# A change to a kernel

A Trainium2 kernel in raw Bass. Each change is traced through the code before it is run; then its result is given, and at the end why.

## The inputs

From the reference program:

~~~python
kernel_name = 'mk_vit_tower_cls_d1_tok_img512_r4_3752cc'
~~~

The reference program's inputs, by name, type and shape:

~~~text
x: float32 [64, 2, 104, 104]
cls_tok: float32 [1, 1, 128]
L0_tok_gamma: float32 [10, 104, 104]
L0_tok_beta: float32 [10, 104, 104]
L0_tok_W: float32 [128, 10, 8, 8]
L0_tok_b: float32 [128]
L0_attn_Wq: float32 [64, 128]
L0_attn_Wk: float32 [64, 128]
L0_attn_Wv: float32 [128, 128]
L0_attn_Wgk1: float32 [16, 128]
L0_attn_Wgk2: float32 [64, 16]
L0_attn_bgk2: float32 [64]
L0_attn_gnorm_w: float32 [32]
L0_attn_Wg: float32 [128, 128]
L0_attn_Wo: float32 [128, 128]
L0_ffn_router_w: float32 [128, 8]
L0_ffn_w1: float32 [8, 128, 512]
L0_ffn_b1: float32 [8, 512]
L0_ffn_w2: float32 [8, 512, 128]
L0_ffn_b2: float32 [8, 128]
L0_ffn_gamma: float32 [8, 128]
L0_ffn_beta: float32 [8, 128]
~~~

## The kernel

This version passes the check below. Parts that the changes do not touch are left out, as marked.

~~~python
from contextlib import ExitStack
import numpy as np
import concourse.bass as bass
from concourse import mybir
DT = mybir.dt
ALU = mybir.AluOpType
ACT = mybir.ActivationFunctionType
AX_X = mybir.AxisListType.X
F32, F16, BF16, I32, U32 = DT.float32, DT.float16, DT.bfloat16, DT.int32, DT.uint32
BATCH, CH, SIDE, PATCH, HALF = 64, 2, 104, 8, 4
GRID = SIDE // PATCH
HGRID = GRID + 1
ROWLEN = PATCH * SIDE
NSHIFT = 5
E_DIM = 128
TOK = GRID * GRID + 1
CHUNK = TOK // 2
NTOK = BATCH * TOK
GROUP = 8
NGROUP = BATCH // GROUP
MROWS, HROWS = GROUP * GRID, GROUP * HGRID
GTOK = GROUP * TOK
PAIRS = BATCH // 2
GPAIRS = GROUP // 2
PT = 2 * TOK
PTILES = -(-PT // 128)
PREST = PT - 128 * (PTILES - 1)
PCOLS = 128 * PTILES
NH, HK, HV = 4, 16, 32
NK = NH * HK
ROWS = 4
NEXP, FF = 8, 512
FC = FF // 128
# ... lines 34 to 41 stand in the diff
REGION = NTOK + SLOT
NTILE = (2 * NTOK + NEXP * (SLOT - 1)) // SLOT
NTILE += NTILE % 2
XW = 130
PAD_ID = 2 * NTOK
LAST_TILE_LAG = 5
NBLOCK = -(-(NTILE + LAST_TILE_LAG) // XBUF)
W_SCALE = 256.0
N_CONCAT = float(CH * NSHIFT * SIDE * SIDE)
EPS_TOK, EPS_LN, EPS_GN, EPS_FFN = 1e-7, 1e-5, 1e-5, 1e-6
def const_layout():
    cols, at = {}, 0
    for name, n in (
# ... lines 55 to 57 left out
        ("tiles_k", 43), ("one_row", 128),
# ... lines 59 to 93 left out
    put("tiles_k")[:] = SLOT * np.arange(43)
    put("one_row")[:] = 1
    return c
def need(eng, sem, value):
    if not isinstance(value, int) or value > 0:
        eng.wait_ge(sem, value)
ARENA_WORDS = 30800
# ... lines 101 to 104 left out
class Chain:
# ... lines 106 to 109 left out
    def link(self, ins):
        self.n += 1
        ins.then_inc(self.sem, 1)
        self.eng.wait_ge(self.sem, self.base + self.n)
    def step(self, ins):
        self.n += 1
        ins.then_inc(self.sem, 1)
# ... lines 117 to 122 left out
def build(nc, a, out_rows):
# ... lines 124 to 126 left out
    y_dram = nc.dram_tensor("y_tokens", (2 * NTOK, E_DIM), F32, kind="Internal").ap()
    with ExitStack() as ctx:
# ... lines 129 to 133 left out
        def con(name, p=128):
            x, y = cols[name]
            return cst[0:p, x:y]
# ... lines 137 to 148 left out
        class Arena:
            def __init__(self, home=arena, at=0, end=ARENA_WORDS):
                self.home, self.at, self.end = home, at, end
            def take(self, *shape, dt=F32):
                n = int(np.prod(shape))
                words = n if dt in (F32, I32, U32) else (n + 1) // 2
                v = self.home[:, self.at:self.at + words]
                self.at += words
                assert self.at <= self.end, self.at
                if dt is not F32:
                    v = v.bitcast(dt)
                if len(shape) > 1:
                    names = " ".join(f"d{i}" for i in range(len(shape)))
                    v = v.rearrange(f"p ({names}) -> p {names}", **{f"d{i}": s for i, s in enumerate(shape)})
                return v
# ... lines 164 to 166 left out
        xm = [A0.take(CH * ROWLEN) for _ in range(2)]
        xh = [A0.take(CH * ROWLEN) for _ in range(2)]
        xmn = [A0.take(GRID, CH * PATCH, PATCH) for _ in range(2)]
        xhn = [A0.take(HGRID, CH * PATCH, PATCH) for _ in range(2)]
# ... lines 171 to 174 left out
        h_words = PAIRS * PTILES * E_DIM
        AP_ = Arena(h[:, :, :, :].rearrange("p a c n -> p (a c n)"), GPAIRS * PTILES * E_DIM, h_words)
        wn = AP_.take(NSHIFT, CH * PATCH * PATCH)
        wn2 = AP_.take(6, E_DIM)
        wgk1 = AP_.take(E_DIM)
        wgk2t = AP_.take(E_DIM)
        bc = AP_.take(E_DIM)
        bet_t, bt_t = AP_.take(NSHIFT, TOK), AP_.take(PCOLS)
        gb = [AP_.take(CH * ROWLEN) for _ in range(2)]
        b1_n = AP_.take(128)
        gbp = [AP_.take(GRID, CH * PATCH, PATCH) for _ in range(2)]
        A1 = Arena()
        xn = A1.take(PTILES, E_DIM)
        xn_t = A1.take(PT)
        e_gk = A1.take(PT)
        e_dk, l_dk, cum, grow = (A1.take(TOK) for _ in range(4))
        def two(*shape, **kw):
            return [A1.take(*shape, **kw) for _ in range(2)]
# ... lines 193 to 195 left out
        val = two(4, E_DIM)
        att = A1.take(NH, 4, CHUNK)
        k_tok = A1.take(128)
        state = A1.take(128)
        o_sq, fac = (A1.take(PT) for _ in range(2))
        o_f = A1.take(PCOLS)
        rs1 = A1.take(PAIRS * PTILES)
        bns2, mv2 = A1.take(PTILES, 6), A1.take(PTILES, 2)
        rs2, rstd2, nb2 = A1.take(PTILES), A1.take(PTILES), A1.take(PTILES)
        row = [A1.take(2, PTILES, XW) for _ in range(ROWS)]
        xn2_t = A1.take(PCOLS)
        lg, mx = A1.take(PTILES, NEXP), A1.take(PTILES, 8)
        mi = A1.take(PTILES, 8, dt=U32)
        ef, oh = A1.take(PTILES, 2), A1.take(PTILES, 2, NEXP)
        om = A1.take(PTILES + 1, NEXP, dt=BF16)
        earlier_tok, same_tile = A1.take(128, dt=BF16), A1.take(128, dt=BF16)
        base, pos, pp = A1.take(NEXP), A1.take(PTILES, NEXP), A1.take(PTILES, 2, NEXP)
        slot_f, dif, edif, den = A1.take(PTILES, 2), A1.take(PTILES), A1.take(PTILES), A1.take(PTILES)
# ... lines 214 to 220 stand in the diff
        pad_row = A1.take(2, XW)
        more, ntiles, tile_end, skip = A1.take(NEXP, 43), A1.take(NEXP), A1.take(NEXP), A1.take(NEXP)
        past, skipped, tab_f = A1.take(NEXP), A1.take(NEXP), A1.take(2)
        assert A1.at <= PHASE1_WORDS, A1.at
        A2 = Arena()
        A2.at = PHASE1_WORDS
        b2_all, gam_all, bet_all = (A2.take(NEXP, E_DIM) for _ in range(3))
        w1_hi, w1_lo = A2.take(NEXP, FF, dt=F16), A2.take(NEXP, FF, dt=F16)
        w2_sb = A2.take(NEXP, FC, E_DIM)
        w1_raw = A2.take(NEXP, FF)
        at = A2.at
        A3 = Arena()
        A3.at = at - NEXP * FF
        x_sl = [A3.take(2, XW) for _ in range(XBUF)]
        x_hi, x_lo = [A3.take(SLOT, dt=F16) for _ in range(2)], [A3.take(SLOT, dt=F16) for _ in range(2)]
        hid = [A3.take(FC, SLOT)]
        assert A3.at <= at
# ... lines 238 to 253 stand in the diff
        y_high = A4.take(NSUM * SUM_ROWS, E_DIM)
        assert A4.at <= at - NEXP * FF
        tile_tab = sb("tile_tab", [1, XBUF * NBLOCK + 1], I32)
        expert_tab = sb("expert_tab", [1, NBLOCK, 2 * XBUF], I32)
        b1_t = sb("b1_t", [128, NEXP * FC])
        ps = [ctx.enter_context(nc.psum_tensor(f"ps{i}", [128, 512], F32)) for i in range(8)]
        names = (
            "c_loaded c_rest cleared wn_loaded gam_loaded bet_loaded w_loaded small_loaded xl0 xl1 edge_done dsum_done asum_done "
            "stat_ps var_done h_out h1_stored h1_loaded ln1_stats ln1_rstd xn_ready xnt_ps xnt_sb qk_ps carry_ps g_ps v_ps "
            "l_ready scan_done e_ready g_copied g_ready v_ready qk_ready sc_ps att_ready kt_ps kt_ready "
            "st_ps state_ready o_ps sq_ready ms_ps lms_ready u_ready fac_ready o_ready ao_ps h1_ready "
            "ln2_stats ln2_rstd xn2_ready xn2t_ps xn2t_sb lg_ps om_ready dif_ready edif_ready rk_ps "
            "slots_ready rank_used lg_ready max_ready best_ready pos_ready gate_done row_copied sc0 sc1 sc2 sc3 "
# ... lines 267 to 273 stand in the diff
        S = {n: sem(n) for n in names}
        high_loaded = [sem(f"high_loaded{n}") for n in range(len(HIGH_PARTS))]
        x_loaded = [S["xl0"], S["xl1"]]
        SPARE[:] = [sem("passed")]
# ... lines 278 to 284 stand in the diff
        LOGITS = PCOLS
        RANKS = LOGITS + NEXP * PTILES
        def pairs(eng, chain, base, step):
            for p in range(PAIRS + LAST_LAG):
                def at(lag, work, *args):
                    q = p - lag
                    if 0 <= q < PAIRS:
                        work(q, q % 2, *args)
                chain.start(base)
                step(at)
                base += chain.n
            return base
        STEADY_TILES = range(2 * XBUF, NTILE // XBUF * XBUF)
        def tiles(eng, chain, base, steps, step):
            experts, loads = [], []
            def iteration(i, u, n):
                if n == 0:
                    regs = [eng.alloc_register(name=f"expert_{len(loads)}_{r}") for r in range(2 * XBUF)]
                    loads.append(regs)
                    experts[:] = [bass.RuntimeValue.of_register_unchecked(r, min_val=0, max_val=NEXP - 1) for r in regs]
                    eng.load(regs, expert_tab[0:1, bass.ds(u, 1), :].rearrange("p o e -> p (o e)"))
                def at(lag, work, *args):
                    q = i - lag
                    if not isinstance(q, int) or 0 <= q < NTILE:
                        work(q, (n - lag) % XBUF, u + (n - lag) // XBUF, experts[XBUF + n - lag], *args)
                step(at)
            for i in range(STEADY_TILES.start):
                chain.start(base)
                iteration(i, i // XBUF, i % XBUF)
                base += chain.n
            u0 = STEADY_TILES.start // XBUF
            with eng.Fori(u0, STEADY_TILES.stop // XBUF) as u:
                for n in range(XBUF):
                    chain.start(base + (XBUF * u + (n - XBUF * u0)) * steps)
                    iteration(XBUF * u + n, u, n)
                    assert chain.n == steps, chain.n
            base += steps * len(STEADY_TILES)
            for i in range(STEADY_TILES.stop, NTILE + LAST_TILE_LAG):
                chain.start(base)
                iteration(i, i // XBUF, i % XBUF)
                base += chain.n
            return base
        def pad_experts(eng, experts):
# ... lines 328 to 330 left out
            for r in regs:
                first = bass.RuntimeValue.of_register_unchecked(r, min_val=0, max_val=NEXP * REGION - SLOT)
                eng.dma_start(xs_dram[bass.ds(first, SLOT), :].rearrange("(p s) w -> p (s w)", s=2),
                              pad_row.rearrange("p s w -> p (s w)")).then_inc(S["pad_gone"], 16)
        def expert_sync(sp):
            sp.wait_ge(S["y_full"], PAIRS)
            sp.dma_start(w1_raw, a["L0_ffn_w1"].rearrange("e d f -> d e f")).then_inc(S["w1_loaded"], 16)
            for e in range(NEXP):
                sp.dma_start(w2_sb[:, e], a["L0_ffn_w2"][e].rearrange("(c f) n -> f c n", c=FC)).then_inc(S["fw_loaded"], 16)
            for dst, name in ((b2_all, "L0_ffn_b2"), (gam_all, "L0_ffn_gamma"), (bet_all, "L0_ffn_beta")):
                src = a[name].rearrange("(o e) n -> o e n", o=1).to_broadcast([128, NEXP, E_DIM])
                sp.dma_start(dst, src).then_inc(S["fw_loaded"], 16)
            sp.wait_ge(S["pad_ready"], 2)
            sp.dma_start(xs_dram[NEXP * REGION:NEXP * REGION + SLOT, :].rearrange("(s p) w -> p s w", s=2), pad_row)\
              .then_inc(S["pad_stored"], 16)
            sp.wait_ge(S["pad_stored"], 16)
            with sp.Fori(0, PAIRS) as p:
                sp.wait_ge(S["h1_ready"], p + 1)
                full = 128 * (PTILES - 1)
                sp.dma_start(h1_dram[bass.ds(p * PT, full), :].rearrange("(c r) n -> r c n", r=128),
                             h[:, bass.ds(p, 1), 0:PTILES - 1, :].rearrange("p o c n -> p (o c) n")).then_inc(S["h1_stored"], 16)
                sp.dma_start(h1_dram[bass.ds(p * PT + full, PREST), :],
                             h[0:PREST, bass.ds(p, 1), PTILES - 1, :].rearrange("p o n -> p (o n)")).then_inc(S["h1_stored"], 16)
            pad_experts(sp, range(0, NEXP // 2))
            sp.wait_ge(S["tab_ready"], 1)
            sp.wait_ge(S["w1_split"], NEXP)
            for sc in scattered:
                sp.wait_ge(sc, 32 * PTILES * PAIRS // ROWS)
            sp.wait_ge(S["pad_gone"], 16 * NEXP)
            def load(i, n):
                need(sp, S["y_ready"], i - XBUF + 1)
                r = sp.value_load(tile_tab[0:1, bass.ds(i, 1)], min_val=0, max_val=NEXP * REGION)
                sp.dma_start(x_sl[n], xs_dram[bass.ds(r, SLOT), :].rearrange("(s p) w -> p s w", s=2))\
                  .then_inc(x_sl_loaded[n], 16)
            for n in range(XBUF):
                load(n, n)
            sp.wait_ge(S["h1_stored"], 32 * PAIRS)
            sp.dma_start(h1_rows, h1_dram.rearrange("(p j) n -> p (j n)", p=128)).then_inc(S["h1_loaded"], 16)
            with sp.Fori(1, NTILE // XBUF) as u:
                for n in range(XBUF):
                    load(XBUF * u + n, n)
# ... lines 372 to 384 stand in the diff
        def out_rows_of(c):
            return h1_rows[:, SUM_ROWS * E_DIM * c:SUM_ROWS * E_DIM * (c + 1)].rearrange("p (j n) -> p j n", n=E_DIM)
        def half_rows(eng, g, par, b):
            img = a["x"][bass.ds(g * GROUP + b, 1)]
# ... lines 389 to 391 left out
        def edge_rows(eng, g, par):
            edge = HALF * SIDE
            imgs = a["x"][bass.ds(g * GROUP, GROUP)]
# ... lines 395 to 400 left out
        def _(sp):
            part = cols["causal"][0]
            sp.dma_start(cst[:, 0:part], a["consts"][:, 0:part]).then_inc(S["c_loaded"], 16)
            def main_rows(g, par, b):
                img = a["x"][bass.ds(g * GROUP + b, 1)]
# ... lines 406 to 423 left out
            def load_group(g, par):
                need(sp, S["xmn_done"], g - 1)
                need(sp, S["xhn_done"], g - 1)
# ... lines 427 to 437 left out
        def _(pool):
# ... lines 439 to 449 left out
            def after(name, pair, each=1, part=1):
                if pair < PAIRS:
                    pool.wait_ge(S[name], each * pair + part)
            def scatter(p, n):
# ... lines 454 to 456 left out
                for t in range(PTILES):
                    rows = 128 if t < PTILES - 1 else PREST
                    for k in range(2):
# ... lines 460 to 462 left out
                            after("max_ready", p + 1)
                        elif (t, k) == (1, 1):
                            after("om_ready", p + 1)
                        elif (t, k) == (2, 0):
# ... lines 467 to 474 stand in the diff
            pool.wait_ge(S["base_ready"], 1)
            pool.memset(pad_row[:, :, 0:129], 0.0).then_inc(S["pad_ready"], 1)
            pool.memset(pad_row[:, :, 129:130], float(PAD_ID)).then_inc(S["pad_ready"], 1)
            for p in range(PAIRS):
                scatter(p, p % ROWS)
            pool.wait_ge(S["fw_loaded"], 16 * (NEXP + 3))
            pool.wait_ge(S["pad_gone"], 16 * NEXP)
            def with_bias(i, n, u, e):
                pool.wait_ge(x_sl_loaded[n], 16 * u + 16)
                need(pool, S["t_ready"], i - 1)
                apart(pool)
                b2 = b2_all[:, bass.ds(e, 1), :].to_broadcast([128, 2, E_DIM])
                pool.tensor_tensor(x_b2[n % 2], x_sl[n][:, :, 0:E_DIM], b2, ALU.add).then_inc(S["xb_ready"], 1)
            def scatter_y(i, n, u, e):
                pool.wait_ge(S["y_ready"], i + 1)
# ... lines 490 to 507 stand in the diff
            def patch_transposes(k, flat, done):
                pe.wait_ge(S[flat], 1)
                for j in range(GRID):
                    ins = pe.transpose(ps[2 + 2 * k + j // 7][:, 65 * (j % 7):65 * (j % 7) + 65],
# ... lines 512 to 547 left out
            def transpose_fill(g, par, k):
                if k == 0:
                    pe.wait_ge(S["xmn_done"], g + 1)
                if k == 4:
                    pe.wait_ge(S["xhn_done"], g + 1)
                    pe.wait_ge(S["xen_done"], g + 1)
                need(pe, S["tr_free"], 8 * g + k - 3)
# ... lines 555 to 557 left out
                ins.then_inc(S["tr_full"], 1)
            def y_tiles(g, par, k):
                if k == 0:
                    pe.wait_ge(S["tr_free"], 8 * g + 8)
                for j in range(2 * k, 2 * k + 2):
# ... lines 563 to 572 left out
                    if t == PTILES - 1:
                        ins.then_inc(S["y_full"], 1)
# ... lines 575 to 616 left out
            def front_transpose(p, par):
                if p == 1:
                    pe.wait_ge(S["h_added"], PAIRS)
# ... lines 620 to 693 left out
            def mean_squares(p, par):
                pe.wait_ge(S["sq_ready"], p + 1)
                need(pe, S["h1_ready"], p)
                pe.matmul(ps[5][:, 0:PT], con("meanv"), o_sq, start=True, stop=True).then_inc(S["ms_ps"], 1)
# ... lines 698 to 703 left out
            def route_transpose(p, par):
                pe.wait_ge(S["xn2_ready"], PTILES * p + PTILES)
                need(pe, S["rank_used"], p)
                for t in range(PTILES):
                    ins = pe.transpose(ps[7][:, 128 * t:128 * t + 128], row[p % ROWS][:, 0, t, 0:128], ident)
# ... lines 709 to 742 left out
            for _ in range(7):
                keep_clock(2)
            pairs(pe, Chain(pe, None), 0, iteration)
            pe.wait_ge(S["cnt_ready"], 1)
            pe.matmul(ps[0][:, 0:NEXP], con("one_row", 1), cnt[0:1, :], start=True, stop=True).then_inc(S["cnt_ps"], 1)
# ... lines 748 to 754 stand in the diff
            pe.wait_ge(S["fw_loaded"], 16 * (NEXP + 3))
            copies = []
            def own(e):
                copies.append(pe.alloc_register(name=f"expert_copy_{len(copies)}"))
                pe.reg_mov(copies[-1], e)
                return bass.RuntimeValue.of_register_unchecked(copies[-1], min_val=0, max_val=NEXP - 1)
            def slots_transpose(i, n, u, e):
                pe.wait_ge(x_sl_loaded[n], 16 * u + 16)
                need(pe, S["xlo_ready"], i - 1)
                for k in range(2):
                    ins = pe.transpose(ps[n % 2][:, 128 * k:128 * k + 128], x_sl[n][:, k, 0:E_DIM], ident)
                ins.then_inc(S["xt_ps"], 1)
            def hidden(i, n, u, e):
# ... lines 768 to 770 left out
                need(pe, S["h_ready"], 4 * (i - 2) + 2)
                for c in range(FC):
                    if c == 2:
                        need(pe, S["h_ready"], 4 * (i - 2) + 4)
                    o = ps[2 + 2 * m + c // 2][:, SLOT * (c % 2):SLOT * (c % 2) + SLOT]
                    f = slice(128 * c, 128 * c + 128)
                    hi = w1_hi[:, bass.ds(e, 1), f].rearrange("p o f -> p (o f)")
                    lo = w1_lo[:, bass.ds(e, 1), f].rearrange("p o f -> p (o f)")
                    pe.matmul(o, hi, x_hi[m], start=True, stop=False)
                    pe.matmul(o, hi, x_lo[m], start=False, stop=False)
                    pe.matmul(o, lo, x_hi[m], start=False, stop=True).then_inc(S["h_ps"], 1)
            def second_layer(i, n, u, e):
                m = n % 2
                e = own(e)
                pe.wait_ge(S["h_ready"], 4 * i + 4)
                need(pe, S["t_ready"], i - 1)
                for k in range(2):
                    for c in range(FC):
                        ins = pe.matmul(ps[6 + m][:, 128 * k:128 * k + 128], hid[m][:, c, 128 * k:128 * k + 128],
                                        w2_sb[:, bass.ds(e, 1), c, :].rearrange("p o n -> p (o n)"),
                                        start=c == 0, stop=c == FC - 1)
                ins.then_inc(S["w2_ps"], 1)
# ... lines 793 to 798 left out
        def _(dve):
# ... lines 800 to 854 left out
            def stats_small(g):
# ... lines 856 to 859 left out
                dve.tensor_tensor(st[0:HROWS, 10:12], m[:, :, 1], st[0:HROWS, 8:10], ALU.subtract).then_inc(S["var_done"], 1)
            def shifts(g):
                m = st[0:HROWS, 4:8].rearrange("r (k a) -> r k a", k=2)
                dve.wait_ge(S["rstd0_done"], g + 1)
# ... lines 864 to 866 left out
                dve.scalar_tensor_tensor(st[0:HROWS, 16:18], m[:, :, 0], -1.0, st[0:HROWS, 14:16],
                                         ALU.mult, ALU.mult).then_inc(S["nb_done"], 1)
            def normalise_edges(g, par):
                dve.wait_ge(S["nb_done"], g + 1)
                need(dve, S["tr_full"], 8 * g - 8)
                dve.tensor_scalar(xhn[par][0:HROWS, 0:HGRID:HGRID - 1], xe[0:HROWS], st[0:HROWS, 14:15], st[0:HROWS, 16:17],
                                  ALU.mult, ALU.add).then_inc(S["xen_done"], 1)
            def scale_fill(g, par, k):
                dve.wait_ge(S["tr_full"], 8 * g + k + 1)
# ... lines 876 to 881 left out
                if k < 4:
                    j0, j1 = MAIN_FILLS[k]
                    v = ps[k][:, 0:MROWS * (j1 - j0)].rearrange("p (j b i) -> p b i j", b=GROUP, i=GRID)
                    put(0, j0, j1, v).then_inc(S["tr_free"], 1)
# ... lines 886 to 888 left out
                for s in range(1, NSHIFT):
# ... lines 890 to 893 left out
                    ins.then_inc(S["tr_free"] if s == NSHIFT - 1 else S["dch"], 1)
                    ch.n += s < NSHIFT - 1
            def tokens_out(g, k):
                dve.wait_ge(S["y_full"], GPAIRS * g + k + 1)
                src = ps[TOKEN_BANKS[(GPAIRS * g + k) % len(TOKEN_BANKS)]][:, 0:PCOLS].rearrange("p (t n) -> p t n", t=PTILES)
                hp = h[:, bass.ds(GPAIRS * g + k, 1), :, :].rearrange("p o t n -> p (o t) n")
                dve.tensor_tensor(hp, src, bt[:, :, :], ALU.add).then_inc(S["h_added"], 1)
# ... lines 901 to 963 left out
            dve.scalar_tensor_tensor(nb1[:, :], mv1[:, :, 0], -1.0, rstd1[:, :], ALU.mult, ALU.mult).then_inc(S["nb1_ready"], 1)
            R = slice(0, CHUNK)
            dve.wait_ge(S["c_rest"], 16)
            def ln2_stats(p, par):
                dve.wait_ge(S["h1_ready"], p + 1)
                apart(dve)
                for t in range(PTILES):
                    ch.step(dve.bn_stats(bns2[:, t], h[:, bass.ds(p, 1), t, :].rearrange("p o n -> p (o n)")))
                ch.settle()
                for t in range(PTILES):
                    ins = dve.bn_aggr(mv2[:, t], bns2[:, t])
                    if t < PTILES - 1:
                        ch.step(ins)
                ins.then_inc(S["ln2_stats"], 1)
            def ln2_shift(p, par):
                dve.wait_ge(S["ln2_rstd"], p + 1)
                dve.scalar_tensor_tensor(nb2, mv2[:, :, 0], -1.0, rstd2, ALU.mult, ALU.mult).then_inc(S["nb2_ready"], 1)
            def scan(p, par):
                dve.wait_ge(S["l_ready"], p + 1)
                need(dve, S["e_ready"], 2 * p)
                dve.tensor_tensor_scan(cum, con("reset"), l_dk, 0.0, ALU.mult, ALU.add).then_inc(S["scan_done"], 1)
            def decayed(p, par):
# ... lines 986 to 988 left out
                for n in range(2):
                    dve.scalar_tensor_tensor(qd[par][:, n, :], ps[1][:, TOK:2 * TOK], con("eo")[:, n:n + 1], decay[par],
                                             ALU.mult, ALU.mult).then_inc(S["qk_ready"], 1)
                dve.tensor_tensor(kd[par], ps[1][:, 2 * TOK:3 * TOK], grow, ALU.mult).then_inc(S["qk_ready"], 1)
            def masked(p, par, n):
# ... lines 994 to 998 left out
                mask = con("causal", CHUNK).unsqueeze(1).unsqueeze(1).to_broadcast([CHUNK, 2, 2, CHUNK])
                dve.tensor_tensor(dst, src, mask, ALU.mult).then_inc(S["att_ready"], 1)
            def gated(p, par):
                dve.wait_ge(S["sq_ready"], p + 1)
                need(dve, S["ao_ps"], p)
                dve.tensor_tensor(o_f[:, 0:PT], ps[4][:, 0:PT], gate[par], ALU.mult).then_inc(S["og_ready"], 1)
            def log_factor(p, par):
                dve.wait_ge(S["lms_ready"], p + 1)
                dve.wait_ge(S["g_ready"], p + 1)
                dve.scalar_tensor_tensor(fac, fac, -0.5, l_g[par], ALU.mult, ALU.subtract).then_inc(S["u_ready"], 1)
            def factored(p, par):
                dve.wait_ge(S["fac_ready"], p + 1)
                dve.wait_ge(S["og_ready"], p + 1)
                dve.tensor_tensor(o_f[:, 0:PT], o_f[:, 0:PT], fac, ALU.mult).then_inc(S["o_ready"], 1)
            def residual(p, par):
# ... lines 1014 to 1025 stand in the diff
            def best_logits(p, par):
                dve.wait_ge(S["lg_ready"], p + 1)
                apart(dve)
                for c in range(PTILES):
                    ins = dve.max(mx[:, c], lg[:, c])
                    if c < PTILES - 1:
                        ch.step(ins)
                ins.then_inc(S["max_ready"], 1)
            def best_experts(p, par):
                dve.wait_ge(S["max_ready"], p + 1)
                apart(dve)
                ch.step(dve.max_index(mi[:, 0], mx[:, 0], lg[:, 0]))
                dve.tensor_tensor(dif[:, :], mx[:, :, 1], mx[:, :, 0], ALU.subtract).then_inc(S["dif_ready"], 1)
                for c in range(1, PTILES):
                    ins = dve.max_index(mi[:, c], mx[:, c], lg[:, c])
                    if c < PTILES - 1:
                        ch.step(ins)
                ins.then_inc(S["best_ready"], 1)
            def one_hot(p, par):
                dve.wait_ge(S["best_ready"], p + 1)
                ch.link(dve.tensor_copy(ef[:], mi[:, :, 0:2]))
                ch.step(dve.tensor_tensor(swap[:, :], ef[:, :, 0], ef[:, :, 1], ALU.is_gt))
# ... lines 1048 to 1050 left out
                ch.link(dve.tensor_tensor(oh[:].rearrange("p c k e -> p (c k) e"), ex, ef3, ALU.is_equal))
                dve.tensor_tensor(om[:, 0:PTILES], oh[:, :, 0], oh[:, :, 1], ALU.add).then_inc(S["om_ready"], 1)
            def positions(p, par):
                dve.wait_ge(S["rk_ps"], p + 1)
                dve.wait_ge(S["edif_ready"], p + 1)
                need(dve, scattered[p % ROWS], 32 * PTILES * (p // ROWS))
                b4 = base[:, :].unsqueeze(1).to_broadcast([128, PTILES, NEXP])
                rk = ps[7][:, RANKS:RANKS + NEXP * PTILES].rearrange("p (c e) -> p c e", c=PTILES)
                ch.step(dve.tensor_tensor(pos[:], rk, b4, ALU.add))
                ch.step(dve.tensor_scalar(den[:, :], edif[:, :], 1.0, None, ALU.add))
                dve.scalar_tensor_tensor(row[p % ROWS][:, 0, :, 129], swap[:, :], float(NTOK), ids[:, 0, :],
                                         ALU.mult, ALU.add).then_inc(S["pos_ready"], 1)
            def gates(p, par):
                dve.wait_ge(S["pos_ready"], p + 1)
                p4 = pos[:].unsqueeze(2).to_broadcast([128, PTILES, 2, NEXP])
                ch.step(dve.tensor_tensor(pp[:], oh[:], p4, ALU.mult))
                dve.tensor_tensor(base[:, :], base[:, :], ps[7][:, RANKS + NEXP * PTILES:RANKS + NEXP * (PTILES + 1)], ALU.add).then_inc(S["rank_used"], 1)
                ch.step(dve.reciprocal(row[p % ROWS][:, 0, :, 128], den[:, :]))
                dve.scalar_tensor_tensor(row[p % ROWS][:, 1, :, 129], swap[:, :], -float(NTOK), ids[:, 1, :],
                                         ALU.mult, ALU.add).then_inc(S["gate_done"], 1)
            def place(p, par):
                dve.wait_ge(S["gate_done"], p + 1)
                ch.step(dve.tensor_reduce(slot_f[:], pp[:], AX_X, ALU.add))
                ch.step(dve.tensor_tensor(row[p % ROWS][:, 1, :, 128], row[p % ROWS][:, 0, :, 128], edif[:, :], ALU.mult))
                ch.link(dve.tensor_scalar(ids[:, :, :], ids[:, :, :], float(PT), None, ALU.add))
                dve.tensor_copy(slot_i[p % ROWS][:], slot_f[:]).then_inc(S["slots_ready"], 1)
            def iteration(at):
# ... lines 1078 to 1088 left out
                at(4, best_experts)
                at(3, ln2_shift)
                at(4, one_hot)
                at(2, factored)
                at(1, masked, 2)
# ... lines 1094 to 1100 stand in the diff
            ch.link(dve.memset(o_f[:, PT:PCOLS], 0.0))
            dve.tensor_copy(ids[:, 0, :], con("tokid")).then_inc(S["base_ready"], 1)
            dve.wait_ge(S["base_ready"], 1)
            ch.link(dve.tensor_scalar(ids[:, 1, :], con("tokid"), float(NTOK), None, ALU.add))
            ch.link(dve.tensor_copy(earlier_tok, con("before")))
            ch.link(dve.tensor_copy(same_tile, con("one_row")))
            dbase = pairs(dve, ch, dbase + ch.n, iteration)
            ch.start(dbase)
            dve.tensor_tensor(cnt[:, :], base[:, :], con("region"), ALU.subtract).then_inc(S["cnt_ready"], 1)
            dve.wait_ge(S["cnt_ps"], 1)
            ch.link(dve.tensor_copy(cnt_all, ps[0][:, 0:NEXP]))
            ch.link(dve.tensor_tensor(pad_f[0:1, :], cnt_all[0:1, :], con("region", 1), ALU.add))
            dve.tensor_copy(pad_i[0:1, :], pad_f[0:1, :]).then_inc(S["pad_first"], 1)
            c1 = cnt_all[:, :].unsqueeze(2).to_broadcast([128, NEXP, 43])
            k1 = con("tiles_k").unsqueeze(1).to_broadcast([128, NEXP, 43])
# ... lines 1116 to 1124 stand in the diff
            ch.link(dve.tensor_tensor(skipped, past, skip[:, :], ALU.mult))
            ch.link(dve.tensor_reduce(tab_f[:, 0:1], past, AX_X, ALU.add))
            ch.link(dve.tensor_reduce(tab_f[:, 1:2], skipped, AX_X, ALU.add))
            ch.link(dve.scalar_tensor_tensor(tab_f[:, 1:2], tile_no, float(SLOT), tab_f[:, 1:2], ALU.mult, ALU.add))
            ch.link(dve.tensor_scalar(tab_f[:, 1:2], tab_f[:, 1:2], float(NEXP * REGION), None, ALU.min))
            dve.tensor_scalar(tab_f[:, 0:1], tab_f[:, 0:1], float(NEXP - 1), None, ALU.min).then_inc(S["tab_f_ready"], 1)
            ch.link(dve.memset(expert_tab[:, :, :], 0))
            dve.wait_ge(S["tab_ps"], 1)
            by_block = ps[1][0:1, 0:XBUF * NBLOCK].rearrange("p (u n) -> p u n", n=XBUF)
# ... lines 1134 to 1139 stand in the diff
            dve.wait_ge(S["fw_loaded"], 16 * (NEXP + 3))
            def lower_half(i, n, u, e):
                m = n % 2
                dve.wait_ge(S["xhi_ready"], i + 1)
                need(dve, S["h_ps"], 4 * (i - 1))
                dve.tensor_tensor(x_lo[m], ps[m][:, 0:SLOT], x_hi[m], ALU.subtract).then_inc(S["xlo_ready"], 1)
            def sums(i, n, u, e):
                m = n % 2
                dve.wait_ge(S["w2_ps"], i + 1)
                dve.wait_ge(S["xb_ready"], i + 1)
                need(dve, S["norm_ready"], i - 1)
                dve.tensor_tensor(res[m], ps[6 + m][:, 0:SLOT].rearrange("p (k n) -> p k n", k=2), x_b2[m],
                                  ALU.add).then_inc(S["t_ready"], 1)
            def tile_stats(i, n, u, e):
                dve.wait_ge(S["t_ready"], i + 1)
                need(dve, S["rstd3_stats"], i)
                ch.step(dve.bn_stats(bns3[:, 0], res[n % 2][:, 0, :]))
                dve.bn_stats(bns3[:, 1], res[n % 2][:, 1, :]).then_inc(S["bns3_ready"], 1)
            def tile_moments(i, n, u, e):
# ... lines 1159 to 1161 left out
                ch.step(dve.bn_aggr(mv3[:, 0], bns3[:, 0]))
                dve.bn_aggr(mv3[:, 1], bns3[:, 1]).then_inc(S["rstd3_stats"], 1)
            def gated_rstd(i, n, u, e):
                dve.wait_ge(S["rstd3_ready"], i + 1)
                dve.tensor_tensor(rg3, rstd3, x_sl[n][:, :, E_DIM], ALU.mult).then_inc(S["gate_ready"], 1)
            def tile_norm(i, n, u, e):
                dve.wait_ge(S["gate_ready"], i + 1)
                need(dve, S["scl_ready"], i)
                for k in range(2):
                    ins = dve.tensor_scalar(nrm[:, k, :], res[n % 2][:, k, :], mv3[:, k, 0:1], rg3[:, k:k + 1],
                                            ALU.subtract, ALU.mult)
                    if k == 0:
                        ch.step(ins)
                ins.then_inc(S["norm_ready"], 1)
            def scaled(i, n, u, e):
                dve.wait_ge(S["norm_ready"], i + 1)
                need(dve, S["y_ready"], i)
                gm = gam_all[:, bass.ds(e, 1), :].to_broadcast([128, 2, E_DIM])
                dve.tensor_tensor(scl, nrm, gm, ALU.mult).then_inc(S["scl_ready"], 1)
# ... lines 1181 to 1191 stand in the diff
                ins.then_inc(S["y_ready"], 1)
            def tile_iteration(at):
                at(0, lower_half)
                at(4, tile_norm)
                at(3, tile_stats)
                at(4, scaled)
                at(3, tile_moments)
                at(4, shifted)
                at(2, sums)
                at(3, gated_rstd)
# ... lines 1202 to 1214 stand in the diff
                high = y_high[:, SUM_ROWS * c:SUM_ROWS * c + SUM_ROWS]
                dve.tensor_tensor(out_rows_of(c), out_rows_of(c), high, ALU.add).then_inc(S["sum_ready"], 1)
        @block.scalar
        def _(act):
            act.preload_act_table_set("natural_log_exp_and_others")
# ... lines 1220 to 1241 left out
            def rstd(g, base):
                act.wait_ge(S["var_done"], g + 1)
                need(act, S["xmn_done"], g)
                need(act, S["xhn_done"], g)
# ... lines 1246 to 1248 left out
                act.activation(st[0:HROWS, 14:16], st[0:HROWS, 12:14], ACT.Exp, scale=-0.5).then_inc(S["rstd0_done"], 1)
            def normalise(g, par):
                act.wait_ge(S["nb_done"], g + 1)
                need(act, S["tr_full"], 8 * g - 12)
                act.activation(xmn[par][0:MROWS], xm[par][0:MROWS, :].rearrange("r (cp j q) -> r j cp q", j=GRID, q=PATCH),
                               ACT.Identity, bias=st[0:MROWS, 17:18], scale=st[0:MROWS, 15:16]).then_inc(S["xmn_done"], 1)
                need(act, S["tr_full"], 8 * g - 8)
                mid = xh[par][0:HROWS, :].rearrange("r (cp w) -> r cp w", w=SIDE)[:, :, HALF:SIDE - HALF]
                act.activation(xhn[par][0:HROWS, 1:GRID], mid.rearrange("r cp (n q) -> r n cp q", q=PATCH), ACT.Identity, bias=st[0:HROWS, 16:17],
                               scale=st[0:HROWS, 14:15]).then_inc(S["xhn_done"], 1)
# ... lines 1259 to 1272 left out
            def normalised(p, dst, rstd, nb, first, done):
                for t in range(PTILES):
                    tile = bass.ds(first + t, 1)
                    act.activation(dst(t), h[:, bass.ds(p, 1), t, :].rearrange("p o n -> p (o n)"), ACT.Identity,
                                   bias=nb[:, tile], scale=rstd[:, tile]).then_inc(S[done], 1)
            def copied(ready, value, dst, src, done):
                act.wait_ge(S[ready], value)
                act.activation(dst, src, ACT.Copy).then_inc(S[done], 1)
# ... lines 1281 to 1283 left out
            def ln2_rstd(p, par):
                act.wait_ge(S["ln2_stats"], p + 1)
                ach.link(act.activation(rs2, mv2[:, :, 1], ACT.Ln, bias=eps[:, 1:2]))
                act.activation(rstd2, rs2, ACT.Exp, scale=-0.5).then_inc(S["ln2_rstd"], 1)
            def ln2(p, par):
                need(act, scattered[p % ROWS], 32 * PTILES * (p // ROWS))
                act.wait_ge(S["nb2_ready"], p + 1)
                normalised(p, lambda t: row[p % ROWS][:, 0, t, 0:128], rstd2, nb2, 0, "xn2_ready")
            def second_rows(p, par):
                act.wait_ge(S["xn2_ready"], PTILES * p + PTILES)
                act.activation(row[p % ROWS][:, 1, :, 0:128], row[p % ROWS][:, 0, :, 0:128], ACT.Copy).then_inc(S["row_copied"], 1)
# ... lines 1295 to 1300 left out
            def log_decay(p, par):
                act.wait_ge(S["qk_ps"], p + 1)
                need(act, S["scan_done"], p)
                ach.link(act.activation(e_dk, ps[1][:, 0:TOK], ACT.Exp, bias=nbgk[:, 0:1], scale=-1.0))
                act.activation(l_dk, e_dk, ACT.Ln, bias=eps[:, 4:5]).then_inc(S["l_ready"], 1)
            def decays(p, par):
# ... lines 1307 to 1309 left out
                act.activation(decay[par], cum, ACT.Exp, scale=eps[:, 5:6]).then_inc(S["e_ready"], 1)
                act.activation(grow, cum, ACT.Exp, scale=eps[:, 6:7]).then_inc(S["e_ready"], 1)
# ... lines 1312 to 1314 left out
            def log_gate(p, par):
                act.wait_ge(S["g_copied"], p + 1)
                need(act, S["u_ready"], p - 1)
                ach.link(act.activation(e_gk, gate[par], ACT.Exp, scale=-1.0))
# ... lines 1319 to 1325 left out
            def state_out(p, par):
                act.wait_ge(S["st_ps"], p + 1)
                need(act, S["o_ps"], p)
                act.activation(state, ps[6][:, 128:256], ACT.Identity, scale=decay[par][:, CHUNK - 1:CHUNK])\
# ... lines 1330 to 1334 left out
            def log_mean_squares(p, par):
                act.wait_ge(S["ms_ps"], p + 1)
                need(act, S["o_ready"], p)
                act.activation(fac, ps[5][:, 0:PT], ACT.Ln, bias=eps[:, 2:3]).then_inc(S["lms_ready"], 1)
# ... lines 1339 to 1350 stand in the diff
            def iteration(at):
                at(0, ln1)
                at(1, values_out)
                at(5, second_rows)
# ... lines 1355 to 1361 left out
                at(0, gate_out)
                at(2, factors)
                at(0, log_decay)
                at(4, gate_ratio)
# ... lines 1366 to 1378 stand in the diff
            act.wait_ge(S["w1_split"], NEXP)
            def upper_half(i, n, u, e):
                m = n % 2
                act.wait_ge(S["xt_ps"], i + 1)
                need(act, S["h_ps"], 4 * (i - 1))
                act.activation(x_hi[m], ps[m][:, 0:SLOT], ACT.Copy).then_inc(S["xhi_ready"], 1)
            def relu(i, n, u, e, chunks):
                m = n % 2
                if 0 in chunks:
                    need(act, S["w2_ps"], i - 1)
                for c in chunks:
                    act.wait_ge(S["h_ps"], 4 * i + c + 2 - c % 2)
                    act.activation(hid[m][:, c, :], ps[2 + 2 * m + c // 2][:, SLOT * (c % 2):SLOT * (c % 2) + SLOT],
                                   ACT.Relu, bias=b1_t[:, bass.ds(e * FC + c, 1)], scale=1.0 / W_SCALE)\
                       .then_inc(S["h_ready"], 1)
            def tile_rstd(i, n, u, e):
                act.wait_ge(S["rstd3_stats"], i + 1)
                need(act, S["gate_ready"], i)
                ach.link(act.activation(ln3, mv3[:, :, 1], ACT.Ln, bias=eps[:, 3:4]))
                act.activation(rstd3, ln3, ACT.Exp, scale=-0.5).then_inc(S["rstd3_ready"], 1)
# ... lines 1399 to 1404 left out
            for c in range(NSUM):
                act.wait_ge(S["sum_ready"], c + 1)
                part = slice(SUM_ROWS * E_DIM * c, SUM_ROWS * E_DIM * (c + 1))
                act.dma_start(out_part[:, part], h1_rows[:, part]).then_inc(S["h_out"], 16)
            act.wait_ge(S["h_out"], 16 * NSUM)
# ... lines 1410 to 1430 left out
~~~

## The check

Each version is built for the chip and then run in the instruction-level simulator with its race detector on. The run must end, and the outputs must be finite and agree with the reference within bounds. A version can fail by a data race, a semaphore race, a deadlock, NaN or inf, wrong values, a read of memory that it has not written, or a refusal by the build. The simulator fills memory that was never written with NaN and refuses most reads of bytes that still belong to an earlier tile.

## Change 1, to the kernel above

~~~diff
--- before.py
+++ after.py
@@ -34,8 +34,8 @@
 PART_ROWS = NTOK // 128
 SUM_ROWS = 5
 NSUM = PART_ROWS // SUM_ROWS
-POOL_SUMS = 6
-HIGH_PARTS = ((0, 1), (1, 5), (5, 9), (9, 13), (13, NSUM))
+HIGH_PARTS = ((0, 2), (2, 7), (7, NSUM))
+YBUF = 4
 SPACER = 256
 XBUF = 8
 SLOT = 256
@@ -214,7 +214,7 @@
         slot_i = [A1.take(PTILES, 2, dt=I32) for _ in range(ROWS)]
         ids = A1.take(2, PTILES)
         swap = A1.take(PTILES)
-        done_f = A1.take(1)
+        done_f, done_k = A1.take(1), A1.take(43)
         cnt = A1.take(NEXP)
         cnt_all, pad_f = A1.take(NEXP), A1.take(NEXP)
         pad_i = A1.take(NEXP, dt=I32)
@@ -238,16 +238,19 @@
         A3.at = at
         hid.append(A3.take(FC, SLOT))
         assert A3.at <= ARENA_WORDS - SPACER
+        A5 = Arena()
+        A5.at = A3.at
         A3.at = 0
         x_b2 = [A3.take(2, E_DIM) for _ in range(2)]
         res = [A3.take(2, E_DIM) for _ in range(2)]
         nrm, scl = A3.take(2, E_DIM), A3.take(2, E_DIM)
-        y_sl = [A3.take(2, E_DIM) for _ in range(2)]
+        y_sl = [A3.take(2, E_DIM) for _ in range(2)] + [A5.take(2, E_DIM) for _ in range(YBUF - 2)]
         bns3, mv3, ln3, rstd3, rg3 = (A3.take(2, 6), A3.take(2, 2), A3.take(2), A3.take(2), A3.take(2))
-        y_id = [A3.take(2, dt=I32) for _ in range(2)]
+        y_id = [A3.take(2, dt=I32) for _ in range(YBUF)]
         y_low = [A3.take(SUM_ROWS, E_DIM) for _ in range(NSUM)]
         h1_rows = h[:, :, :, :].rearrange("p a c n -> p (a c n)")[:, 0:PART_ROWS * E_DIM]
         spacer = arena[0:1, ARENA_WORDS - SPACER:ARENA_WORDS]
+        assert A5.at <= ARENA_WORDS - SPACER
         assert A3.at <= PHASE1_WORDS, (A3.at, PHASE1_WORDS)
         A4 = Arena()
         A4.at = PHASE1_WORDS
@@ -267,7 +270,7 @@
             "base_ready og_ready nb1_ready nb2_ready w1_loaded fw_loaded w1_upper w1_split "
             "cnt_ready cnt_ps tab_f_ready tab_ps pad_first pad_ready tab_ready pad_gone pad_stored xs0 "
             "xs1 xs2 xs3 xs4 xs5 xs6 xs7 norm_ready scl_ready gate_ready bns3_ready xt_ps xhi_ready xlo_ready "
-            "h_ps h_ready w2_ps xb_ready t_ready rstd3_stats rstd3_ready y_ready yg0 yg1 low_loaded low_ready pool_low sum_ready rstd0_done nb_done xmn_done xhn_done tr_full tr_free y_full "
+            "h_ps h_ready w2_ps xb_ready t_ready rstd3_stats rstd3_ready y_ready yg0 yg1 yg2 yg3 low_loaded low_known low_ready sum_ready rstd0_done nb_done xmn_done xhn_done tr_full tr_free y_full "
             "spaced h_added dch ach xen_done wn_ps wt_ready gam_flat gam_ps gam_ready bet_flat bet_ps bet_ready "
             "w_ps gk2_ready gk_ps w_ready bt_ps bt_copied bt_turned bt_ready "
         ).split()
@@ -278,7 +281,7 @@
         block = ctx.enter_context(nc.Block())
         x_sl_loaded = [S[f"xs{n}"] for n in range(XBUF)]
         scattered = [S[f"sc{n}"] for n in range(ROWS)]
-        y_gone = [S["yg0"], S["yg1"]]
+        y_gone = [S[f"yg{n}"] for n in range(YBUF)]
         TOKEN_BANKS = (4, 5, 7)
         CLEAR_ST, CLEAR_XH0, CLEAR_XE, CLEAR_XH1, CLEAR_BET, CLEAR_ALL = 1, 2, 3, 4, 6, 10
         LAST_LAG = 5
@@ -372,13 +375,15 @@
             for i in range(NTILE // XBUF * XBUF, NTILE):
                 load(i, i % XBUF)
             y_half = y_dram.rearrange("(k p j) n -> k p j n", k=2, p=128)
-            low_done = sp.value_load(tile_tab[0:1, XBUF * NBLOCK:XBUF * NBLOCK + 1], min_val=16, max_val=16 * NTILE)
+            sp.wait_ge(S["low_known"], 1)
+            low_done = sp.value_load(tile_tab[0:1, XBUF * NBLOCK:XBUF * NBLOCK + 1], min_val=32, max_val=32 * (NTILE // YBUF))
             for gone in y_gone:
                 sp.wait_ge(gone, low_done)
             for c in range(NSUM):
+                sp.wait_ge(S["y_ready"], NTILE - XBUF + 2 + c // 3)
                 sp.dma_start(y_low[c], y_half[0, :, SUM_ROWS * c:SUM_ROWS * c + SUM_ROWS]).then_inc(S["low_loaded"], 16)
             for gone in y_gone:
-                sp.wait_ge(gone, 32 * (NTILE // 2))
+                sp.wait_ge(gone, 32 * (NTILE // YBUF))
             for part, (c0, c1) in enumerate(HIGH_PARTS):
                 some = slice(SUM_ROWS * c0, SUM_ROWS * c1)
                 sp.dma_start(y_high[:, some], y_half[1, :, some]).then_inc(high_loaded[part], 16)
@@ -467,8 +472,9 @@
                             after("att_ready", p + 4, 4, 4)
                         elif (t, k) == (2, 1):
                             after("gate_done", p + 1)
-                        pool.memset(spacer, 0.0).then_inc(S["spaced"], 1)
-                        pool.wait_ge(S["spaced"], 2 * (PTILES * p + t) + k + 1)
+                        if p < PAIRS - 4:
+                            pool.memset(spacer, 0.0).then_inc(S["spaced"], 1)
+                            pool.wait_ge(S["spaced"], 2 * (PTILES * p + t) + k + 1)
                         pool.indirect_dma_start(
                             xs_dram, bass.IndirectOffsetOnAxis(ap=slot_i[n][0:rows, t, k:k + 1], axis=0),
                             row[n][0:rows, k, t, :], None).then_inc(scattered[n], 16)
@@ -490,18 +496,14 @@
                 apart(pool)
                 for k in range(2):
                     pool.indirect_dma_start(
-                        y_dram, bass.IndirectOffsetOnAxis(ap=y_id[n % 2][:, k:k + 1], axis=0),
-                        y_sl[n % 2][:, k, :], None, bounds_check=2 * NTOK - 1, oob_is_err=False,
-                    ).then_inc(y_gone[n % 2], 16)
+                        y_dram, bass.IndirectOffsetOnAxis(ap=y_id[n % YBUF][:, k:k + 1], axis=0),
+                        y_sl[n % YBUF][:, k, :], None, bounds_check=2 * NTOK - 1, oob_is_err=False,
+                    ).then_inc(y_gone[n % YBUF], 16)
             def tile_iteration(at):
                 at(2, with_bias)
                 at(5, scatter_y)
             pool.wait_ge(S["tab_ready"], 1)
             tiles(pool, Chain(pool, None), 0, 0, tile_iteration)
-            pool.wait_ge(S["h1_loaded"], 16)
-            pool.wait_ge(S["low_loaded"], 16 * NSUM)
-            for c in range(NSUM - POOL_SUMS, NSUM):
-                pool.tensor_tensor(out_rows_of(c), out_rows_of(c), y_low[c], ALU.add).then_inc(S["pool_low"], 1)
         @block.tensor
         def _(pe):
             pe.wait_ge(S["c_loaded"], 16)
@@ -748,7 +750,8 @@
             pe.wait_ge(S["tab_f_ready"], 1)
             pe.transpose(ps[1][0:1, 0:128], tab_f[:, 0:1], ident)
             pe.transpose(ps[1][0:1, 128:256], tab_f[:, 1:2], ident).then_inc(S["tab_ps"], 1)
-            for _ in range(8):
+            pe.wait_ge(scattered[(PAIRS - 2) % ROWS], 32 * PTILES * ((PAIRS - 2) // ROWS + 1))
+            for _ in range(9):
                 keep_clock(0)
             pe.wait_ge(S["tab_ready"], 1)
             pe.wait_ge(S["w1_split"], NEXP)
@@ -1014,12 +1017,11 @@
                 dve.wait_ge(S["ao_ps"], p + 1)
                 hp = h[:, bass.ds(p, 1), :, :].rearrange("p o c n -> p (o c n)")
                 dve.tensor_tensor(hp, hp, ps[5][:, 0:PCOLS], ALU.add).then_inc(S["h1_ready"], 1)
-            def lower_weights(p, par):
-                if p < NEXP // 2:
-                    for e in (2 * p, 2 * p + 1):
-                        dve.wait_ge(S["w1_upper"], e + 1)
-                        dve.scalar_tensor_tensor(w1_lo[:, e], w1_raw[:, e], W_SCALE, w1_hi[:, e],
-                                                 ALU.mult, ALU.subtract).then_inc(S["w1_split"], 1)
+            def lower_weights():
+                for e in range(NEXP):
+                    dve.wait_ge(S["w1_upper"], e + 1)
+                    dve.scalar_tensor_tensor(w1_lo[:, e], w1_raw[:, e], W_SCALE, w1_hi[:, e],
+                                             ALU.mult, ALU.subtract).then_inc(S["w1_split"], 1)
             def logits_out(p, par):
                 dve.wait_ge(S["lg_ps"], p + 1)
                 dve.tensor_copy(lg[:], ps[7][:, LOGITS:RANKS].rearrange("p (c e) -> p c e", c=PTILES)).then_inc(S["lg_ready"], 1)
@@ -1094,7 +1096,6 @@
                 at(1, masked, 3)
                 at(0, scan)
                 at(4, positions)
-                at(3, lower_weights)
             ch.start(dbase)
             ch.link(dve.tensor_copy(base[:, :], con("region")))
             ch.link(dve.memset(om[:, PTILES:PTILES + 1], 0.0))
@@ -1116,9 +1117,6 @@
             ch.link(dve.tensor_tensor(more, c1, k1, ALU.is_gt))
             ch.link(dve.tensor_reduce(ntiles[:, :], more, AX_X, ALU.add))
             ch.link(dve.tensor_tensor_scan(tile_end[:, :], con("one_row")[:, 0:NEXP], ntiles[:, :], 0.0, ALU.mult, ALU.add))
-            ch.link(dve.tensor_scalar(done_f[0:1, :], tile_end[0:1, NEXP - 2:NEXP - 1], 16.0, 16.0, ALU.mult, ALU.add))
-            ch.link(dve.tensor_scalar(done_f[0:1, :], done_f[0:1, :], float(16 * NTILE), None, ALU.min))
-            ch.link(dve.tensor_copy(tile_tab[0:1, XBUF * NBLOCK:XBUF * NBLOCK + 1], done_f[0:1, :]))
             ch.link(dve.tensor_scalar(skip[:, :], ntiles[:, :], -float(SLOT), float(REGION), ALU.mult, ALU.add))
             tile_no = con("slotid")[:, 0:1]
             ch.link(dve.tensor_scalar(past, tile_end[:, :], tile_no, None, ALU.is_le))
@@ -1134,6 +1132,12 @@
             ch.link(dve.tensor_copy(expert_tab[:, :, XBUF:2 * XBUF], by_block))
             ch.link(dve.tensor_copy(expert_tab[:, 1:NBLOCK, 0:XBUF], by_block[:, 0:NBLOCK - 1, :]))
             dve.tensor_copy(tile_tab[:, 0:XBUF * NBLOCK], ps[1][0:1, 128:128 + XBUF * NBLOCK]).then_inc(S["tab_ready"], 1)
+            lower_weights()
+            ch.link(dve.tensor_scalar(done_f[0:1, :], tile_end[0:1, NEXP - 2:NEXP - 1], float(SLOT // YBUF), None, ALU.mult))
+            ch.link(dve.tensor_scalar(done_k[0:1, :], con("tiles_k", 1), done_f[0:1, 0:1], None, ALU.is_lt))
+            ch.link(dve.tensor_reduce(done_f[0:1, :], done_k[0:1, :], AX_X, ALU.add))
+            ch.link(dve.tensor_scalar(done_f[0:1, :], done_f[0:1, :], 32.0, None, ALU.mult))
+            dve.tensor_copy(tile_tab[0:1, XBUF * NBLOCK:XBUF * NBLOCK + 1], done_f[0:1, :]).then_inc(S["low_known"], 1)
             dbase += ch.n
             dve.wait_ge(S["tab_ready"], 1)
             dve.wait_ge(S["pad_gone"], 16 * NEXP)
@@ -1181,11 +1185,11 @@
             def shifted(i, n, u, e):
                 g = x_sl[n][:, :, E_DIM]
                 dve.wait_ge(S["scl_ready"], i + 1)
-                need(dve, y_gone[n % 2], 32 * (XBUF // 2 * u + n // 2))
-                ch.step(dve.tensor_copy(y_id[n % 2], x_sl[n][:, :, E_DIM + 1]))
+                need(dve, y_gone[n % YBUF], 32 * (XBUF // YBUF * u + n // YBUF))
+                ch.step(dve.tensor_copy(y_id[n % YBUF], x_sl[n][:, :, E_DIM + 1]))
                 be = bet_all[:, bass.ds(e, 1), :].rearrange("p o n -> p (o n)")
                 for k in range(2):
-                    ins = dve.scalar_tensor_tensor(y_sl[n % 2][:, k, :], be, g[:, k:k + 1], scl[:, k, :],
+                    ins = dve.scalar_tensor_tensor(y_sl[n % YBUF][:, k, :], be, g[:, k:k + 1], scl[:, k, :],
                                                    ALU.mult, ALU.add)
                     if k == 0:
                         ch.step(ins)
@@ -1202,13 +1206,10 @@
             dbase = tiles(dve, ch, dbase, DVE_TILE, tile_iteration)
             dve.wait_ge(S["h1_loaded"], 16)
             dve.wait_ge(S["low_loaded"], 16 * NSUM)
-            for c in range(NSUM - POOL_SUMS):
+            for c in range(NSUM):
                 dve.tensor_tensor(out_rows_of(c), out_rows_of(c), y_low[c], ALU.add).then_inc(S["low_ready"], 1)
             for c in range(NSUM):
-                if c < NSUM - POOL_SUMS:
-                    dve.wait_ge(S["low_ready"], c + 1)
-                else:
-                    dve.wait_ge(S["pool_low"], c - (NSUM - POOL_SUMS) + 1)
+                dve.wait_ge(S["low_ready"], c + 1)
                 for part, (c0, c1) in enumerate(HIGH_PARTS):
                     if c == c0:
                         dve.wait_ge(high_loaded[part], 16)
@@ -1339,12 +1340,10 @@
             def factors(p, par):
                 act.wait_ge(S["u_ready"], p + 1)
                 act.activation(fac, fac, ACT.Exp).then_inc(S["fac_ready"], 1)
-            def upper_weights(p, par):
-                if p < NEXP // 2:
-                    if p == 0:
-                        act.wait_ge(S["w1_loaded"], 16)
-                    for e in (2 * p, 2 * p + 1):
-                        act.activation(w1_hi[:, e], w1_raw[:, e], ACT.Copy, scale=W_SCALE).then_inc(S["w1_upper"], 1)
+            def upper_weights():
+                act.wait_ge(S["w1_loaded"], 16)
+                for e in range(NEXP):
+                    act.activation(w1_hi[:, e], w1_raw[:, e], ACT.Copy, scale=W_SCALE).then_inc(S["w1_upper"], 1)
             def gate_ratio(p, par):
                 act.wait_ge(S["dif_ready"], p + 1)
                 act.activation(edif[:, :], dif[:, :], ACT.Exp).then_inc(S["edif_ready"], 1)
@@ -1366,13 +1365,13 @@
                 at(1, state_out)
                 at(3, ln2)
                 at(0, decays)
-                at(2, upper_weights)
             act.wait_ge(S["ln1_stats"], PAIRS)
             ach.start(3 * NGROUP)
             ach.link(act.activation(rs1, mv1[:, :, 1], ACT.Ln, bias=eps[:, 1:2]))
             act.activation(rstd1[:, :], rs1, ACT.Exp, scale=-0.5).then_inc(S["ln1_rstd"], 1)
             act.wait_ge(S["nb1_ready"], 1)
             abase = pairs(act, ach, 3 * NGROUP + ach.n, iteration)
+            upper_weights()
             act.wait_ge(S["pad_ready"], 2)
             pad_experts(act, range(NEXP // 2, NEXP))
             act.wait_ge(S["tab_ready"], 1)
~~~

### Trace

**Step 1: hunks in order.**
- Constants: POOL_SUMS goes, HIGH_PARTS drops to 3 parts, YBUF = 4.
- Phase-1 arena: `done_k` takes 43 words.
- Arena A5 starts behind `hid[1]` and holds `y_sl[2:4]`. `y_id` becomes four buffers.
- Semaphores: `yg2 yg3 low_known` arrive, `pool_low` goes.
- `y_gone` has 4 entries.
- SP tail: waits on `low_known`, new limits, per-chunk `y_ready` waits.
- Pool: spacer only for `p < PAIRS - 4`; scatter_y indexes modulo 4; tail adds removed.
- PE: a wait on `scattered[2]`, then 9 keep_clock calls instead of 8.
- DVE and ACT: weight splitting moves behind the pair loops.
- DVE: the `done_f` calculation moves and changes; `shifted` uses YBUF; final sums are all on DVE.

**Step 2: constants.** TOK = 170, NTOK = 10880, PART_ROWS = 85, NSUM = 17. NTILE = (21760 + 2040)//256 = 92, already even. NBLOCK = ceil(97/8) = 13. 92 = 4·23, so each y slot serves 23 tiles and its semaphore ends at 736 = `32 * (NTILE // YBUF)`. The semaphore total is unchanged: names +3 −1, high_loaded −2.

**Step 3: space.** Does A5 fit? With P = PHASE1_WORDS, A2 takes 3072 + 4096 + 4096 + 4096, so `at` = P + 15360. `hid[1]` ends at P + 16384 and A5 at P + 16896. The limit is 30800 − 256 = 30544, so P ≤ 13648 is required. From below, A3 needs x_b2, res, nrm+scl and y_sl at 512 each (2048), small tiles 22, y_id 8, y_low 17·640 = 10880: 12958 words, 4 more than before. A1 has two-buffer lines left out; with sizes guessed from their uses it lands near 12920 with done_k. P itself is on a line left out. The window 12958 to 13648 is wide, but the low edge cannot be closed from printed lines.

**Step 4: aliases of the new buffers.** `y_sl[2:4]` lie above `hid[1]` and below `spacer`, so they meet neither. Only phase-0 data could have used those words, and its consumers finished before the pair loops began; PE waits `h_added` PAIRS in `front_transpose`. `done_k` and `done_f` lie under y_low. Their last reader is the `tile_tab` copy that increments `low_known`, and SP executes `sp.wait_ge(S["low_known"], 1)` before any y_low load. The chain's links also order every earlier read of `tile_end`.

**Step 5: y ring.** `shifted` waits `y_gone[n % YBUF]` for `32 * (XBUF // YBUF * u + n // YBUF)`. Tile 0: 0. Tile 3: 0. Tile 4 (u=0, n=4): 32 on slot 0, tile 0 scattered. Tile 45 (u=5, n=5): 32·11 on slot 1, and tiles 1, 5, ..., 41 are 11. Tile 91 (u=11, n=3): 32·22 on slot 3, tiles 3 to 87 are 22. Pool reads and increments with the same `n % YBUF`. Both DMAs add 16 and only complete multiples of 32 are awaited. No later scatter on that slot can be issued before its `shifted` has seen the previous total, so a fill-in by later increments is excluded.

**Step 6: when are low rows complete?** Row ids put the larger expert in the high half through `swap`, so low ids never come from expert 7. They lie in tiles below T = `tile_end[NEXP-2]`. Required on slot 0: ceil(T/4) tiles. The code forms 64T, counts `tiles_k` = 256k below it, and multiplies by 32. T = 5: 320, k = 0 and 1 qualify, giving 64; slot 0 has tiles 0 and 4. T = 92: 5888, k = 0..22, giving 736, the declared maximum. T = 8: 512, k = 0,1, giving 64. Slots with fewer tiles below T wait for one later tile, which always exists as 92 is divisible by 4. k reaches 42, more than 22. Values are exact in fp32. Later tiles write only high rows or dropped pads, so reading `y_half[0]` does not meet their bytes.

**Step 7: legality of the new DVE operations.** `con("tiles_k", 1)` is [1,43], `done_k[0:1, :]` is [1,43], and the scalar pointer `done_f[0:1, 0:1]` is [1,1] fp32, all at partition 0. Each before the final `tile_tab` copy is linked, so the stale same-engine scalar read that the Trainium skill describes for VectorE is closed by the semaphore wait in `link`. `done_f` as reduce output follows the linked compare that read it.

**Step 8: tile_tab.** `tab_ready` now fires before column 104 is written. SP loads columns 0..91 meanwhile: other bytes. Column 104 is read only after `low_known`.

**Step 9: weight split moved.** ACT: pairs, w1_loaded, eight `w1_upper`. DVE: eight waits, eight `w1_split`. SP has queued w1 long before. SP loads x_sl over `w1_raw` only after `w1_split` 8. ACT writes x_hi and hid after the same wait, DVE x_lo after `xhi_ready`, and PE also waits. Could there be a cycle? ACT's upper_weights precedes its `pad_ready` wait and needs nothing from DVE's tail; DVE's `pad_gone` wait comes after lower_weights. SP's pad_experts uses counts produced earlier. No cycle. The chain base takes `dbase += ch.n` after the new links, so the count follows; lower_weights uses no chain.

**Step 10: PE wait.** `scattered[(30) % 4]` = slot 2, value 32·3·8 = 768. Pairs 2, 6, ..., 30 are 8, each adding 6·16 = 96: 768. Pool's scatters need nothing from PE after the pairs. keep_clock's body is left out; its call already stood here, and DVE's read of ps[0] into `cnt_all` precedes `tab_f_ready`.

**Step 11: spacer.** For p < 28 the wait values stay `2*(3p+t)+k+1`, maximum 168. No printed line waits on `spaced` elsewhere. The DMA's own inputs are guarded by lines 454 to 456, left out and unchanged; the conditional `after` waits remain.

**Step 12: SP pacing and final sums.** `NTILE - XBUF + 2 + c // 3` goes from 86 to 91 at c = 16, below 92; all tile loads are already issued, so it ends. Removing Pool's adds removes its waits for h1_loaded and low_loaded; DVE has both itself. DVE adds all 17 low chunks, then waits `low_ready` c+1 before each high add. Parts begin at c = 0, 2, 7, covering 17. y_high (10880 words) overwrites weights after every slot reached 736, hence after all tiles.

**Step 13: weighing.** No ordering fault was found. The riskiest new access is the early y_low load from `y_dram`, closed by `sp.wait_ge(gone, low_done)` with the ceil(T/4) count. Residual risk is the unseen PHASE1_WORDS against 12958, which would be a build refusal. The forecast is that the version should pass.

Verdict before the run: it passes the check (chance of passing: 87 in 100).

### Result

The version passed the check. It also gave the right result on a Trainium2 chip.

## Why change 1 passed

A near version failed with a semaphore race:

~~~text
SemaphoreRace: SP (I-775) waits for semaphore $211 yg0 >= 656, which can be met by Pool (I-2407) (incremented it to 656) and also by Pool (I-2410) (incremented it to 672): on hardware the wait may pass after either.
~~~

From that version to this one (the hunks that bear on the fault; 2 others are left out):

~~~diff
--- before.py
+++ after.py
@@ -215,5 +215,5 @@
         ids = A1.take(2, PTILES)
         swap = A1.take(PTILES)
-        done_f = A1.take(1)
+        done_f, done_k = A1.take(1), A1.take(43)
         cnt = A1.take(NEXP)
         cnt_all, pad_f = A1.take(NEXP), A1.take(NEXP)
@@ -1117,7 +1118,4 @@
             ch.link(dve.tensor_reduce(ntiles[:, :], more, AX_X, ALU.add))
             ch.link(dve.tensor_tensor_scan(tile_end[:, :], con("one_row")[:, 0:NEXP], ntiles[:, :], 0.0, ALU.mult, ALU.add))
-            ch.link(dve.tensor_scalar(done_f[0:1, :], tile_end[0:1, NEXP - 2:NEXP - 1], 32.0 / YBUF, 32.0 - 32.0 / YBUF, ALU.mult, ALU.add))
-            ch.link(dve.tensor_scalar(done_f[0:1, :], done_f[0:1, :], float(32 * (NTILE // YBUF)), None, ALU.min))
-            ch.link(dve.tensor_copy(tile_tab[0:1, XBUF * NBLOCK:XBUF * NBLOCK + 1], done_f[0:1, :]))
             ch.link(dve.tensor_scalar(skip[:, :], ntiles[:, :], -float(SLOT), float(REGION), ALU.mult, ALU.add))
             tile_no = con("slotid")[:, 0:1]
@@ -1136,4 +1134,9 @@
             dve.tensor_copy(tile_tab[:, 0:XBUF * NBLOCK], ps[1][0:1, 128:128 + XBUF * NBLOCK]).then_inc(S["tab_ready"], 1)
             lower_weights()
+            ch.link(dve.tensor_scalar(done_f[0:1, :], tile_end[0:1, NEXP - 2:NEXP - 1], float(SLOT // YBUF), None, ALU.mult))
+            ch.link(dve.tensor_scalar(done_k[0:1, :], con("tiles_k", 1), done_f[0:1, 0:1], None, ALU.is_lt))
+            ch.link(dve.tensor_reduce(done_f[0:1, :], done_k[0:1, :], AX_X, ALU.add))
+            ch.link(dve.tensor_scalar(done_f[0:1, :], done_f[0:1, :], 32.0, None, ALU.mult))
+            dve.tensor_copy(tile_tab[0:1, XBUF * NBLOCK:XBUF * NBLOCK + 1], done_f[0:1, :]).then_inc(S["low_known"], 1)
             dbase += ch.n
             dve.wait_ge(S["tab_ready"], 1)
~~~

The easiest place to break is the early load of `y_low` from `y_dram`: SP waits on each `y_gone` for a value computed on the device. Each tile adds 32 to its slot's semaphore in two DMAs of 16. A wait value is unambiguous where it is a whole tile's total, because `shifted` holds back the slot's next scatter until that total is reached.

The near version computed `32.0 / YBUF` times T plus `32.0 - 32.0 / YBUF`, that is 8T + 24 with T = `tile_end[NEXP-2]`. It never rounded down to a tile. The message's 656 gives T = 79, and 656 = 20·32 + 16: half of the next tile's pair. I-2407 reaches 656 and I-2410 reaches 672, likely the two scatters of that tile, with no wait of `shifted` between them.

The passing version counts `tiles_k` below 64T (`ALU.is_lt`, then `tensor_reduce`) and multiplies by 32.0. For T = 79, k = 0 to 19 qualify, giving 640, the end of tile 76 on slot 0. The rule comes from the message; the Trainium skill's page on DMA agrees that intermediate counts do not tell which bytes landed. Recounted, 8T + 24 is never below the needed total, so early data loss was not the fault there (on a chip, not run).

The trace in hindsight. Steps 5 and 6 decided it: the ring admits full multiples of 32 and the new count yields them. Recounts agree: 92 tiles, 23 per slot, 736; T = 5 gives 64; 768 for `scattered`; 168 for `spaced`; 86 to 91 for `y_ready`; 12958 and 13648 words. Step 3 rested on a guess of A1's size, with `PHASE1_WORDS` not printed; the build settles that doubt. Steps 10 and 11 leaned on left-out lines, the body of `keep_clock` and the waits at the head of `scatter`; the pass found no fault there. The trace checked rounding through T = 5, 8 and 92, but did not spell out what a total between two tiles would do at SP's wait.

To carry over. When a wait value is computed at run time for a semaphore raised by several DMAs per slot, check for remainders of the tile count, not just exact multiples, that the value is always a whole slot's total at which the next DMAs are held back, unless the DMAs that the wait does not count are ordered after the wait.
